# A change to a kernel

A Trainium2 kernel in raw Bass. Each change is traced through the code before it is run; then its result is given, and at the end why.

## The inputs

From the reference program:

~~~python
kernel_name = 'mk_xattn_ffn_d1_seqx_r4_8e2e26'
~~~

The reference program's inputs, by name, type and shape:

~~~text
x: float32 [4, 512, 256]
ctx_768: float32 [4, 512, 192]
L0_xattn_Wq: float32 [256, 256]
L0_xattn_bq: float32 [256]
L0_xattn_Wk: float32 [192, 256]
L0_xattn_bk: float32 [256]
L0_xattn_Wv: float32 [192, 256]
L0_xattn_bv: float32 [256]
L0_ffn_Wr: float32 [8, 256]
L0_ffn_W1: float32 [8, 1024, 256]
L0_ffn_b1: float32 [8, 1024]
L0_ffn_W2: float32 [8, 256, 1024]
L0_ffn_b2: float32 [8, 256]
~~~

## The kernel

This version passes the check below. Parts that the changes do not touch are left out, as marked.

~~~python
from contextlib import ExitStack
import concourse.bass as bass
from concourse import mybir
F32 = mybir.dt.float32
F16 = mybir.dt.float16
BF16 = mybir.dt.bfloat16
I32 = mybir.dt.int32
ALU = mybir.AluOpType
ACT = mybir.ActivationFunctionType
AX = mybir.AxisListType
P = 128
B, LQ, D = 4, 512, 256
LK, TXT = 512, 192
E, M = 8, 1024
EPS = 1e-5
SCALE = float(D) ** -0.5
QT = LQ // P
KT = LK // P
NT = B * QT
DC = D // P
MC = M // P
TXT2 = TXT - P
N = NT * P
ROW = D + 4
TR = 2 * P
REGION = TR + N
TILES = (2 * N + E * (TR - 1)) // TR
UNITS = 2 * E
RING = 3
XR = 2
QUARTERS = 4
MQ = MC // QUARTERS
def projection_order():
    def steps(name, b, count):
        return [(name, b, k) for k in range(count)]
    order = steps("k", 0, DC) + steps("v", 0, KT) + steps("xt", 0, DC) + steps("q", 0, DC)
    for b in range(B):
        if b:
            order += steps("x2t", b - 1, DC) + steps("logits", b - 1, 1)
        if b + 1 < B:
            order += steps("k", b + 1, DC) + steps("xt", b + 1, DC) + steps("v", b + 1, KT) + steps("q", b + 1, DC)
        if b:
            order += steps("rank", b - 1, 1)
    order += steps("x2t", B - 1, DC) + steps("logits", B - 1, 1) + steps("rank", B - 1, 1)
    return {use: n for n, use in enumerate(order)}
def taken_by_vector(use, n):
    return use[0] == "rank" or (use[0] in ("v", "q") and n % 2 == 1)
def build(nc, x, ctxT, Wq, bq, Wk, bk, Wv, bv, WrT, W1T, b1, W2T, b2, rows, out):
    uses = projection_order()
    with ExitStack() as ctx:
        def psum(name, shape, dt=F32):
            return ctx.enter_context(nc.psum_tensor(name, shape, dt))
        def sem(name):
            return ctx.enter_context(nc.semaphore(name))
        def sb(name, shape, dt=F32, scope=ctx):
            return scope.enter_context(nc.sbuf_tensor(name, shape, dt))
        w1h = sb("w1h", [P, E, DC * M], F16)
        w1l = sb("w1l", [P, E, DC * M], F16)
        w2h = sb("w2h", [P, E, MC * D], F16)
        w2l = sb("w2l", [P, E, MC * D], F16)
        ident = sb("ident", [P, P])
        before = sb("before", [P, P], BF16)
        ones = sb("ones", [P, P], BF16)
        half = sb("half", [P, NT])
        rank8 = sb("rank8", [P, QT, E])
        token = sb("token", [P, NT])
        lane = sb("lane", [P, 2])
        spare = sb("spare", [P, 2])
        b1_sb = sb("b1_sb", [P, E, MC])
        steps = sb("steps", [P, N // TR])
        tile_no = sb("tile_no", [P, TILES])
        expert_no = sb("expert_no", [P, E])
        none = sb("none", [P, E])
        sq = sb("sq", [P, UNITS, 2])
        total = sb("total", [P, UNITS, 2])
        bound = sb("bound", [P, UNITS, 2])
        power = sb("power", [P, UNITS, 2], I32)
        up = sb("up", [P, UNITS, 2], I32)
        down = sb("down", [P, UNITS, 2], I32)
        undo = sb("undo", [P, E])
        warm = sb("warm", [P, 2])
        base = sb("base", [P, E])
# ... lines 83 to 88 left out
        def sa(name, shape, dt=F32):
            return sb(name, shape, dt, attn)
# ... lines 91 to 137 left out
        def sm(name, shape, dt=F32):
            return sb(name, shape, dt, moe)
        g = sm("g", [P, MC, TR])
        b2_sb = sm("b2_sb", [P, E, D])
        xt = sm("xt", [P, XR, 2, ROW])
# ... lines 143 to 152 left out
        proj = [psum(f"proj{i}", [P, 512]) for i in range(2)]
# ... lines 154 to 168 left out
        prep = sem("prep")
        consts = sem("consts")
        bqs_ready = sem("bqs_ready")
        b1q_ready = sem("b1q_ready")
        proj_full = sem("proj_full")
        proj_free = [sem(f"proj_free{i}") for i in range(2)]
        stats1_ready = sem("stats1_ready")
        stats2_ready = sem("stats2_ready")
        ln_var = sem("ln_var")
        ln_rstd = sem("ln_rstd")
        xn_ready = sem("xn_ready")
        ln2_var = sem("ln2_var")
        ln2_rstd = sem("ln2_rstd")
        xn2_ready = sem("xn2_ready")
        bv_added = sem("bv_added")
        s_full = sem("s_full")
        max_ready = sem("max_ready")
        p_ready = sem("p_ready")
        t_full = sem("t_full")
        pt_ready = sem("pt_ready")
        inv_ready = sem("inv_ready")
        o_full = sem("o_full")
        x2_ready = sem("x2_ready")
        lz_ready = sem("lz_ready")
        ez_ready = sem("ez_ready")
        chosen_ready = sem("chosen_ready")
        gate_ready = sem("gate_ready")
        sent = [sem(f"sent{i}") for i in range(2)]
        staged_in = [sem(f"staged_in{i}") for i in range(RING)]
        squared = sem("squared")
        summed = sem("summed")
        scale_ready = sem("scale_ready")
        high_ready = sem("high_ready")
        low_ready = sem("low_ready")
        chain = sem("chain")
        tables_ready = sem("tables_ready")
        spare_set = sem("spare_set")
        stored = sem("stored")
        added = sem("added")
        xt_in = [sem(f"xt_in{i}") for i in range(XR)]
        half_done = sem("half_done")
        turned = sem("turned")
        xs_ready = sem("xs_ready")
        h_full = sem("h_full")
        g_ready = sem("g_ready")
        gs_ready = sem("gs_ready")
        y_full = sem("y_full")
        y_ready = sem("y_ready")
        xs_high = sem("xs_high")
# ... lines 218 to 221 left out
        def bank_of(*use):
            return proj[uses[use] % 2]
        def unit_tiles(u):
            e = u // 2
            return (w1h[:, e, :], w1l[:, e, :]) if u % 2 == 0 else (w2h[:, e, :], w2l[:, e, :])
        def wait_rows(eng, t, slot):
            eng.wait_ge(xt_in[slot], t * (16 // XR) + (16 - slot * (16 // XR)))
        block = ctx.enter_context(nc.Block())
        @block.sync
        def _(sp):
            def load_unit(u):
                if u >= RING:
                    sp.wait_ge(low_ready, u - RING + 1)
                src = W1T[u // 2] if u % 2 == 0 else W2T[u // 2]
                c = DC if u % 2 == 0 else MC
                sp.dma_start(staged[:, u % RING, :].rearrange("p (c n) -> p c n", c=c),
                             src.rearrange("(c p) n -> p c n", p=P)).then_inc(staged_in[u % RING], 16)
            def load_ctx(b):
                if b:
                    sp.wait_ge(proj_full, uses["v", b - 1, KT - 1] + 1)
                sp.dma_start(ctx_sb[:, 0, :], ctxT[b, 0:P, :]).then_inc(ctx_in, 16)
                sp.dma_start(ctx_sb[0:TXT2, 1, :], ctxT[b, P:TXT, :]).then_inc(ctx_in, 16)
# ... lines 244 to 254 left out
            load_ctx(1)
            for u in range(RING, UNITS):
                if u % QT == 1 and u // QT + 1 < B:
                    load_ctx(u // QT + 1)
# ... lines 259 to 262 left out
            sp.wait_ge(stored, 16 * B)
            sp.wait_ge(low_ready, UNITS - 1)
            def load_rows(t, slot):
                if not isinstance(t, int) or t >= XR:
                    sp.wait_ge(half_done, t * 2 - (2 * XR - 2))
                first = sp.value_load(row_of[0:1, bass.ds(t, 1)], min_val=0, max_val=E * REGION - TR)
                sp.dma_start(xt[:, slot, :, :],
                             rows[bass.ds(first, TR), :].rearrange("(h p) d -> p h d", p=P)).then_inc(xt_in[slot], 16)
            load_rows(0, 0)
            load_rows(1, 1)
            sp.dma_start(b2_sb[:], b2.partition_broadcast(P)).then_inc(b2_in, 16)
            load_rows(2, 0)
            with sp.Fori(XR + 1, TILES - 1, XR) as t:
                for k in range(XR):
                    load_rows(t + k, (k + 1) % XR)
            sp.wait_ge(spare_set, 16)
            sp.wait_ge(added, 32 * TILES)
        @block.gpsimd
        def _(pool):
            nc.gpsimd.memset(ident[:], 0.0).then_inc(prep, 1)
            nc.gpsimd.memset(ones[:], 1.0).then_inc(prep, 1)
            nc.gpsimd.memset(send[0][:], 0.0).then_inc(prep, 1)
            nc.gpsimd.memset(half[:], -0.5)
            nc.gpsimd.memset(none[:], 0.0)
            nc.gpsimd.memset(sq[:], 0.0)
            nc.gpsimd.memset(warm[:], 0.0)
            pool.wait_ge(prep, 3)
            nc.gpsimd.affine_select(out=ident[:], in_=ident[:], compare_op=ALU.not_equal, fill=1.0, base=0,
                                    pattern=[[-1, P]], channel_multiplier=1)
            nc.gpsimd.affine_select(out=before[:], in_=ones[:], compare_op=ALU.is_gt, fill=0.0, base=0,
                                    pattern=[[1, P]], channel_multiplier=-1)
            exact = dict(allow_small_or_imprecise_dtypes=True)
            nc.gpsimd.iota(rank8[:], pattern=[[0, QT], [-1, E]], base=E, channel_multiplier=0, **exact)
            nc.gpsimd.iota(token[:], pattern=[[P, NT]], base=0, channel_multiplier=1, **exact)
            nc.gpsimd.iota(steps[:], pattern=[[TR, N // TR]], base=0, channel_multiplier=0, **exact)
            nc.gpsimd.iota(tile_no[:], pattern=[[1, TILES]], base=0, channel_multiplier=0, **exact)
            nc.gpsimd.iota(expert_no[:], pattern=[[1, E]], base=0, channel_multiplier=0, **exact)
            nc.gpsimd.iota(lane[:], pattern=[[P, 2]], base=0, channel_multiplier=1, **exact)
            nc.gpsimd.iota(spare[:], pattern=[[P, 2]], base=N, channel_multiplier=1, **exact)
            nc.gpsimd.iota(base[:], pattern=[[REGION, E]], base=TR, channel_multiplier=0, **exact).then_inc(consts, 1)
            for e in range(E):
                pool.dma_start(rows[e * REGION:e * REGION + TR, :].rearrange("(h p) d -> p h d", p=P),
                               send[0][:, 0:2, :]).then_inc(zeros_set, 16)
            pool.dma_start(out[N:N + TR, :].rearrange("(h p) d -> p h d", p=P),
                           send[0][:, 0:2, 0:D]).then_inc(spare_set, 16)
            pool.wait_ge(b_in, 48)
            def rsqrt(which, b, var, done):
                pool.wait_ge(var, b + 1)
                nc.gpsimd.tensor_tensor(rstd[:, which, b * QT:(b + 1) * QT], vare[:, which, b * QT:(b + 1) * QT],
                                        half[:, b * QT:(b + 1) * QT], ALU.pow).then_inc(done, 1)
            def add_all(u):
                pool.wait_ge(squared, u + 1)
                nc.gpsimd.partition_all_reduce(total[:, u, :], sq[:, u, :], P, bass.bass_isa.ReduceOp.add).then_inc(summed, 1)
            def add_bv(b):
                pool.wait_ge(xn_ready, b + 1)
                for q in range(QT):
                    nc.gpsimd.tensor_tensor(x_sb[:, b % 2, q, :], x_sb[:, b % 2, q, :], bv_sb[:], ALU.add).then_inc(bv_added, 1)
            def send_rows(b, k):
                pool.wait_ge(gate_ready, b + 1)
                for q in range(QT):
                    pool.indirect_dma_start(out=rows, out_offset=bass.IndirectOffsetOnAxis(ap=place[:, b, k, q:q + 1], axis=0),
                                            in_=send[b % 2][:, q, :], in_offset=None).then_inc(sent[b % 2], 16)
            pool.wait_ge(b1q_ready, 1)
            rsqrt(0, 0, ln_var, ln_rstd)
            add_bv(0)
            for b in range(B - 1):
                add_all(QT * b)
                if b >= 2:
                    send_rows(b - 2, 0)
                rsqrt(0, b + 1, ln_var, ln_rstd)
                add_all(QT * b + 1)
                if b >= 2:
                    send_rows(b - 2, 1)
                add_bv(b + 1)
                add_all(QT * b + 2)
                rsqrt(1, b, ln2_var, ln2_rstd)
                add_all(QT * b + 3)
            add_all(UNITS - 4)
            send_rows(B - 3, 0)
            send_rows(B - 3, 1)
            rsqrt(1, B - 1, ln2_var, ln2_rstd)
            add_all(UNITS - 3)
            send_rows(B - 2, 0)
            add_all(UNITS - 2)
            send_rows(B - 2, 1)
            send_rows(B - 1, 0)
            add_all(UNITS - 1)
            send_rows(B - 1, 1)
            pool.wait_ge(stored, 16 * B)
            pool.wait_ge(spare_set, 16)
            def scatter(t, u):
                if not isinstance(t, int) or t:
                    pool.wait_ge(added, t * 32)
                for r in range(2):
                    pool.wait_ge(y_ready, t * 2 + (r + 1))
                    pool.sem_inc(half_done, 1)
                    pool.indirect_dma_start(out=out, out_offset=bass.IndirectOffsetOnAxis(ap=idx[:, u, r:r + 1], axis=0),
                                            in_=y2[:, u, r, :], in_offset=None, compute_op=ALU.add).then_inc(added, 16)
            scatter(0, 0)
            with pool.Fori(1, TILES - 1, 2) as t:
                for k in range(2):
                    scatter(t + k, (k + 1) % 2)
        @block.tensor
        def _(pe):
            pe.wait_ge(wk_in, 32)
            def begin(use):
                n = uses[use]
                if n >= 2:
                    pe.wait_ge(proj_free[n % 2], n // 2)
                return proj[n % 2]
            def taken(use):
                pe.wait_ge(proj_free[uses[use] % 2], uses[use] // 2 + 1)
            part = [P, TXT2]
            def keys(b):
                pe.wait_ge(ctx_in, 32 * (b + 1))
                for c in range(DC):
                    bank = begin(("k", b, c))
                    for t in range(2):
                        i = nc.tensor.matmul(bank[:, 0:LK], wk_sb[0:part[t], t, c * P:(c + 1) * P],
                                             ctx_sb[0:part[t], t, :], start=(t == 0), stop=(t == 1))
                    i.then_inc(proj_full, 1)
            def values(b):
                for k in range(KT):
                    bank = begin(("v", b, k))
                    for t in range(2):
                        i = nc.tensor.matmul(bank[:, 0:D], ctx_sb[0:part[t], t, k * P:(k + 1) * P],
                                             wv_sb[0:part[t], t, :], start=(t == 0), stop=(t == 1))
                    i.then_inc(proj_full, 1)
            def turn_rows(name, b, src):
                for c in range(DC):
                    bank = begin((name, b, c))
                    for q in range(QT):
                        i = nc.tensor.transpose(bank[:, q * P:(q + 1) * P], src[:, q, c * P:(c + 1) * P], ident[:])
                    i.then_inc(proj_full, 1)
            def turn_x(b):
                pe.wait_ge(xn_ready, b + 1)
                turn_rows("xt", b, xn)
            def queries(b):
                taken(("xt", b, 0))
                taken(("xt", b, 1))
                for c in range(DC):
                    bank = begin(("q", b, c))
                    for t in range(DC):
                        i = nc.tensor.matmul(bank[:, 0:LQ], wq_sb[:, t, c * P:(c + 1) * P], normT[:, t, :],
                                             start=(t == 0), stop=(t == DC - 1))
                    i.then_inc(proj_full, 1)
            def scores(b, q):
                n = QT * b + q
                if q == 0:
                    taken(("q", b, 0))
                    taken(("q", b, 1))
                if n >= 2:
                    pe.wait_ge(p_ready, n - 1)
                for c in range(DC):
                    i = nc.tensor.matmul(s_ps[n % 2][:, 0:LK], qT[:, c, q * P:(q + 1) * P], kT[:, c, :],
                                         start=(c == 0), stop=(c == DC - 1))
                i.then_inc(s_full, 1)
            def turn_probs(b, q):
                n = QT * b + q
                pe.wait_ge(p_ready, n + 1)
                if n >= 2:
                    pe.wait_ge(pt_ready, n - 1)
                for k in range(KT):
                    i = nc.tensor.transpose(t_ps[n % 2][:, k * P:(k + 1) * P], probs[:, n % 2, k * P:(k + 1) * P], ident[:])
                i.then_inc(t_full, 1)
            def attend(b, q):
                n = QT * b + q
                pe.wait_ge(pt_ready, n + 1)
                if n >= 2:
                    pe.wait_ge(x2_ready, n - 1)
                for k in range(KT):
                    i = nc.tensor.matmul(o_ps[n % 2][:, 0:D], probsT[:, n % 2, k, :], v_sb[:, k, :],
                                         start=(k == 0), stop=(k == KT - 1))
                i.then_inc(o_full, 1)
            def turn_normal(b):
                pe.wait_ge(xn2_ready, b + 1)
                turn_rows("x2t", b, send[b % 2])
            def logits(b):
                bank = begin(("logits", b, 0))
                taken(("x2t", b, 0))
                taken(("x2t", b, 1))
                for q in range(QT):
                    for c in range(DC):
                        i = nc.tensor.matmul(bank[:, q * E:(q + 1) * E], normT[:, c, q * P:(q + 1) * P],
                                             wr_sb[:, c, :], start=(c == 0), stop=(c == DC - 1))
                i.then_inc(proj_full, 1)
            def ranks(b):
                bank = begin(("rank", b, 0))
                pe.wait_ge(chosen_ready, b + 1)
                m = chosen[:].rearrange("p q e -> p (q e)")
                n = QT * E
                nc.tensor.matmul(bank[:, 0:n], before[:], m, start=True, stop=False, skip_group_check=True)
                for k in range(1, QT):
                    nc.tensor.matmul(bank[:, k * E:n], ones[:], m[:, 0:n - k * E], start=False, stop=False,
                                     skip_group_check=True)
                for k in range(QT):
                    i = nc.tensor.matmul(bank[:, n:n + E], ones[:], m[:, k * E:(k + 1) * E], start=False,
                                         stop=(k == QT - 1), skip_group_check=True)
                i.then_inc(proj_full, 1)
            keys(0)
            pe.wait_ge(w_in, 48)
            values(0)
            pe.wait_ge(consts, 1)
            turn_x(0)
            queries(0)
            pe.wait_ge(wr_in, 16)
            for b in range(B):
                last = b == B - 1
                scores(b, 0)
                scores(b, 1)
                if b:
                    turn_normal(b - 1)
                turn_probs(b, 0)
                scores(b, 2)
                if b:
                    logits(b - 1)
                turn_probs(b, 1)
                attend(b, 0)
                scores(b, 3)
                turn_probs(b, 2)
                attend(b, 1)
                if not last:
                    keys(b + 1)
                turn_probs(b, 3)
                attend(b, 2)
                if not last:
                    turn_x(b + 1)
                else:
                    ranks(b - 1)
                attend(b, 3)
                if not last:
                    values(b + 1)
                    queries(b + 1)
                    if b:
                        ranks(b - 1)
            turn_normal(B - 1)
            logits(B - 1)
            ranks(B - 1)
            pe.wait_ge(tables_ready, 1)
            def turn_tile(t, slot):
                wait_rows(pe, t, slot)
                for c in range(DC):
                    for r in range(2):
                        i = nc.tensor.transpose(xT_ps[:, c * TR + r * P:c * TR + (r + 1) * P],
                                                xt[:, slot, r, c * P:(c + 1) * P], ident[:])
                i.then_inc(turned, 1)
            def hidden(t, e):
                pe.wait_ge(xs_ready, t + 1)
                for m in range(MC):
                    k = 0
                    for w, r in ((w1h, xh), (w1h, xl), (w1l, xh)):
                        for c in range(DC):
                            at = c * M + m * P
                            i = nc.tensor.matmul(h_ps[m // MQ][:, (m % MQ) * TR:(m % MQ + 1) * TR],
                                                 w[:, bass.ds(e, 1), at:at + P].rearrange("p a n -> p (a n)"),
                                                 r[:, c, :], start=(k == 0), stop=(k == 3 * DC - 1))
                            k += 1
                    if m % MQ == MQ - 1:
                        i.then_inc(h_full, 1)
            def second(t, e):
                for chunks in (range(0, MC - MQ), range(MC - MQ, MC)):
                    for r in range(2):
                        if chunks[0] == 0 and (not isinstance(t, int) or t):
                            pe.wait_ge(y_ready, t * 2 + (r - 1))
                        for m in chunks:
                            if r == 0 and m % MQ == 0:
                                pe.wait_ge(gs_ready, t * QUARTERS + (m // MQ + 1))
                            parts = ((gh, w2h), (gh, w2l), (gl, w2h))
                            for k, (l, w) in enumerate(parts):
                                i = nc.tensor.matmul(y_ps[r][:, 0:D], l[:, m, r * P:(r + 1) * P],
                                                     w[:, bass.ds(e, 1), m * D:(m + 1) * D].rearrange("p a n -> p (a n)"),
                                                     start=(m == 0 and k == 0), stop=(m == MC - 1 and k == 2))
                        if chunks[-1] == MC - 1:
                            i.then_inc(y_full, 1)
            def tile(t, nxt):
                e = pe.value_load(expert_of[0:1, bass.ds(t, 1)], min_val=0, max_val=E - 1)
                hidden(t, e)
                if nxt is not None:
                    turn_tile(t + 1, nxt)
                second(t, e)
            turn_tile(0, 0)
            pe.wait_ge(low_ready, UNITS)
            tile(0, 1)
            tile(1, 0)
# ... lines 547 to 551 left out
        def _(act):
# ... lines 553 to 556 left out
            act.wait_ge(bk_in, 16)
            def take(use, out_ap, in_ap, bias=None, scale=1.0):
                n = uses[use]
                if taken_by_vector(use, n):
                    return
                act.wait_ge(proj_full, n + 1)
                if bias is None:
                    nc.scalar.activation(out_ap, in_ap, ACT.Copy, scale=scale).then_inc(proj_free[n % 2], 1)
                else:
                    nc.scalar.activation(out_ap, in_ap, ACT.Identity, bias=bias, scale=scale).then_inc(proj_free[n % 2], 1)
            def soft(b, q):
                n = QT * b + q
                act.wait_ge(max_ready, n + 1)
                if n >= 2:
                    act.wait_ge(t_full, n - 1)
                nc.scalar.activation(probs[:, n % 2, :], s_ps[n % 2][:, 0:LK], ACT.Exp, bias=negmax[:, n:n + 1],
                                     accum_out=rowsum[:, n:n + 1]).then_inc(p_ready, 1)
            def take_turned(b, q):
                n = QT * b + q
                act.wait_ge(t_full, n + 1)
                if n >= 2:
                    act.wait_ge(o_full, n - 1)
                nc.scalar.activation(probsT[:, n % 2, :, :].rearrange("p a b -> p (a b)"), t_ps[n % 2][:],
                                     ACT.Copy).then_inc(pt_ready, 1)
            def square(u):
                act.wait_ge(staged_in[u % RING], 16 * (u // RING + 1))
                nc.scalar.activation(unit_tiles(u)[1].bitcast(BF16), staged[:, u % RING, :], ACT.Square,
                                     accum_out=sq[:, u, 0:1]).then_inc(squared, 1)
            def high(u):
                act.wait_ge(scale_ready, u + 1)
                nc.scalar.activation(unit_tiles(u)[0], staged[:, u % RING, :], ACT.Copy,
                                     scale=up[:, u, 0:1].bitcast(F32)).then_inc(high_ready, 1)
            def exps(b):
                act.wait_ge(lz_ready, b + 1)
                nc.scalar.activation(ez[:], less_top[:], ACT.Exp).then_inc(ez_ready, 1)
            def keys(b):
                for c in range(DC):
                    take(("k", b, c), kT[:, c, :], bank_of("k", b, c)[:, 0:LK], bias=bk_sb[:, c:c + 1])
            def values(b):
                for k in range(KT):
                    take(("v", b, k), v_sb[:, k, :], bank_of("v", b, k)[:, 0:D])
            def queries(b):
                for c in range(DC):
                    take(("q", b, c), qT[:, c, :], bank_of("q", b, c)[:, 0:LQ], bias=bqs_sb[:, c:c + 1], scale=SCALE)
            def turned_rows(name, b):
                for c in range(DC):
                    take((name, b, c), normT[:, c, :], bank_of(name, b, c)[:])
            def store(b):
                act.wait_ge(x2_ready, QT * (b + 1))
                if b:
                    act.wait_ge(stored, 16 * b)
                act.dma_start(out[b * LQ:(b + 1) * LQ, :].rearrange("(t p) d -> p t d", p=P),
                              x_sb[:, b % 2, :, :]).then_inc(stored, 16)
            def load_x(b):
                act.wait_ge(xn2_ready, b - 1)
                act.wait_ge(stored, 16 * (b - 1))
                act.dma_start(x_sb[:, b % 2, :, :], x[b].rearrange("(t p) d -> p t d", p=P)).then_inc(x_in[b % 2], 16)
# ... lines 614 to 617 left out
            queries(0)
            act.wait_ge(consts, 1)
            def take_logits(b):
                take(("logits", b, 0), lg[:].rearrange("p a b -> p (a b)"), bank_of("logits", b, 0)[:, 0:QT * E])
# ... lines 622 to 668 left out
            def gelu_table():
                nc.scalar.activation(warm[:, 1:2], warm[:, 0:1], ACT.Gelu).then_inc(warmed, 1)
# ... lines 671 to 673 left out
            def gelus(t):
                e = act.value_load(expert_of[0:1, bass.ds(t, 1)], min_val=0, max_val=E - 1)
                for s in range(QUARTERS):
                    act.wait_ge(h_full, t * QUARTERS + (s + 1))
                    for m in range(s * MQ, (s + 1) * MQ):
                        i = nc.scalar.activation(g[:, m, :], h_ps[s][:, (m % MQ) * TR:(m % MQ + 1) * TR], ACT.Gelu,
                                                 bias=b1_sb[:, bass.ds(e, 1), m:m + 1].rearrange("p a n -> p (a n)"),
                                                 scale=down[:, bass.ds(e * 2, 1), 0:1].rearrange("p a n -> p (a n)").bitcast(F32))
                    i.then_inc(g_ready, 1)
# ... lines 683 to 689 left out
        def _(dve):
            links = [0]
            def link(ins):
                links[0] += 1
                ins.then_inc(chain, 1)
                dve.wait_ge(chain, links[0])
            def set_out():
                dve.wait_ge(b_in, 48)
                dve.wait_ge(consts, 1)
                nc.vector.tensor_scalar(bqs_sb[:], bq_sb[:], SCALE, None, ALU.mult).then_inc(bqs_ready, 1)
                link(nc.vector.tensor_tensor(b1q[:], b1_sb[:], b1_sb[:], ALU.mult))
                link(nc.vector.tensor_scalar(b1q[:], b1q[:], 4.0, None, ALU.mult))
                nc.vector.tensor_reduce(sq[:].rearrange("p (e k) c -> p e k c", k=2)[:, :, 0, 1], b1q[:], AX.X,
                                        ALU.add).then_inc(b1q_ready, 1)
                link(nc.vector.tensor_copy(nextrow[:, 0, :], base[:]))
            def take(use, out_ap, in_ap, *ops):
                n = uses[use]
                if not taken_by_vector(use, n):
                    return
                dve.wait_ge(proj_full, n + 1)
                if ops:
                    nc.vector.tensor_scalar(out_ap, in_ap, *ops).then_inc(proj_free[n % 2], 1)
                else:
                    nc.vector.tensor_copy(out_ap, in_ap).then_inc(proj_free[n % 2], 1)
            def aggregate(which, b, ready, done):
                dve.wait_ge(ready, QT * (b + 1))
                for q in range(QT):
                    i = nc.vector.bn_aggr(mv[:, which, QT * b + q, :], stats[:, which, QT * b + q, :])
                link(i)
                tiles = slice(QT * b, QT * (b + 1))
                nc.vector.tensor_scalar(vare[:, which, tiles], mv[:, which, tiles, 1], EPS, None, ALU.add).then_inc(done, 1)
            def normal(which, b, q, dst, src):
                n = QT * b + q
                return nc.vector.tensor_scalar(dst, src, mv[:, which, n, 0:1], rstd[:, which, n:n + 1],
                                               ALU.subtract, ALU.mult)
            def ln1_moments(b):
                dve.wait_ge(x_in[b % 2], 16 * (b // 2 + 1))
                for q in range(QT):
                    nc.vector.bn_stats(stats[:, 0, QT * b + q, :], x_sb[:, b % 2, q, :]).then_inc(stats1_ready, 1)
                aggregate(0, b, stats1_ready, ln_var)
            def ln1_apply(b):
                dve.wait_ge(ln_rstd, b + 1)
                if b:
                    dve.wait_ge(proj_full, uses["xt", b - 1, 1] + 1)
                for q in range(QT):
                    i = normal(0, b, q, xn[:, q, :], x_sb[:, b % 2, q, :])
                i.then_inc(xn_ready, 1)
            def ln2_apply(b):
                dve.wait_ge(ln2_rstd, b + 1)
                if b >= 2:
                    dve.wait_ge(sent[b % 2], 32 * QT * (b // 2))
                if b == 0:
                    dve.wait_ge(zeros_set, 16 * E)
                    dve.wait_ge(spare_set, 16)
                for q in range(QT):
                    i = normal(1, b, q, send[b % 2][:, q, 0:D], x_sb[:, b % 2, q, :])
                i.then_inc(xn2_ready, 1)
            def row_max(b, q):
                n = QT * b + q
                dve.wait_ge(s_full, n + 1)
                nc.vector.tensor_reduce(negmax[:, n:n + 1], s_ps[n % 2][:, 0:LK], AX.X, ALU.max,
                                        negate=True).then_inc(max_ready, 1)
            def invert(b, q):
                n = QT * b + q
                dve.wait_ge(p_ready, n + 1)
                nc.vector.reciprocal(rowinv[:, n:n + 1], rowsum[:, n:n + 1]).then_inc(inv_ready, 1)
            def residual(b, q):
                n = QT * b + q
                dve.wait_ge(inv_ready, n + 1)
                dve.wait_ge(o_full, n + 1)
                dve.wait_ge(bv_added, n + 1)
                nc.vector.scalar_tensor_tensor(out=x_sb[:, b % 2, q, :], in0=o_ps[n % 2][:, 0:D], scalar=rowinv[:, n:n + 1],
                                               in1=x_sb[:, b % 2, q, :], op0=ALU.mult, op1=ALU.add).then_inc(x2_ready, 1)
                dve.wait_ge(x2_ready, n + 1)
                nc.vector.bn_stats(stats[:, 1, n, :], x_sb[:, b % 2, q, :]).then_inc(stats2_ready, 1)
            def scale(u):
                dve.wait_ge(summed, u + 1)
                nc.vector.tensor_scalar(bound[:, u, 0:1], total[:, u, 0:1], 2.0, 2.0 ** -100, ALU.mult, ALU.max)
                link(nc.vector.scalar_tensor_tensor(out=bound[:, u, 1:2], in0=total[:, u, 0:1], scalar=4.0 * D,
                                                    in1=total[:, u, 1:2], op0=ALU.mult, op1=ALU.add))
                link(nc.vector.tensor_scalar(power[:, u, :], bound[:, u, :].bitcast(I32), 24, None, ALU.logical_shift_right))
                link(nc.vector.tensor_scalar(down[:, u, :], power[:, u, :], 2.0 ** 23, 49 * 2.0 ** 23, ALU.mult, ALU.add))
                nc.vector.tensor_scalar(up[:, u, :], power[:, u, :], -2.0 ** 23, 205 * 2.0 ** 23, ALU.mult,
                                        ALU.add).then_inc(scale_ready, 1)
            def low(u):
                dve.wait_ge(high_ready, u + 1)
                hi, lo = unit_tiles(u)
                nc.vector.scalar_tensor_tensor(out=lo, in0=staged[:, u % RING, :], scalar=up[:, u, 0:1].bitcast(F32),
                                               in1=hi, op0=ALU.mult, op1=ALU.subtract).then_inc(low_ready, 1)
            def wide(a):
                return a.unsqueeze(2).to_broadcast([P, QT, E])
            def route_logits(b):
                n = uses["logits", b, 0]
                dve.wait_ge(proj_free[n % 2], n // 2 + 1)
                link(nc.vector.tensor_reduce(top[:], lg[:], AX.X, ALU.max))
                nc.vector.tensor_tensor(less_top[:], lg[:], wide(top[:]), ALU.subtract).then_inc(lz_ready, 1)
            def route_first(b):
                dve.wait_ge(lz_ready, b + 1)
                link(nc.vector.scalar_tensor_tensor(out=first_at[:], in0=less_top[:], scalar=0.0, in1=rank8[:],
                                                    op0=ALU.is_equal, op1=ALU.mult))
                link(nc.vector.tensor_reduce(first8[:], first_at[:], AX.X, ALU.max))
                link(nc.vector.tensor_tensor(first_one[:], rank8[:], wide(first8[:]), ALU.is_equal))
            def route_second(b):
                dve.wait_ge(ez_ready, b + 1)
                nc.vector.tensor_reduce(first_exp[:], ez[:], AX.X, ALU.max)
                link(nc.vector.scalar_tensor_tensor(out=others[:], in0=first_one[:], scalar=-2.0,
                                                    in1=ez[:], op0=ALU.mult, op1=ALU.add))
                link(nc.vector.tensor_reduce(second_exp[:], others[:], AX.X, ALU.max))
                link(nc.vector.tensor_tensor(second_at[:], others[:], wide(second_exp[:]), ALU.is_equal))
                link(nc.vector.tensor_tensor(second_at[:], second_at[:], rank8[:], ALU.mult))
                link(nc.vector.tensor_reduce(second8[:], second_at[:], AX.X, ALU.max))
                link(nc.vector.tensor_tensor(second_one[:], rank8[:], wide(second8[:]), ALU.is_equal))
                nc.vector.tensor_tensor(chosen[:], first_one[:], second_one[:], ALU.add).then_inc(chosen_ready, 1)
            def route_gates(b):
                to = send[b % 2]
                link(nc.vector.tensor_tensor(exp_sum[:], first_exp[:], second_exp[:], ALU.add))
                link(nc.vector.reciprocal(exp_inv[:], exp_sum[:]))
                nc.vector.tensor_tensor(to[:, :, D], first_exp[:], exp_inv[:], ALU.mult)
                nc.vector.tensor_tensor(to[:, :, D + 1], second_exp[:], exp_inv[:], ALU.mult)
                nc.vector.tensor_copy(to[:, :, D + 2], first8[:])
                nc.vector.tensor_copy(to[:, :, D + 3], token[:, QT * b:QT * (b + 1)])
            def route_places(b):
                n = uses["rank", b, 0]
                bank = proj[n % 2]
                dve.wait_ge(proj_full, n + 1)
                ahead = nextrow[:, b, :].unsqueeze(1).to_broadcast([P, QT, E])
                link(nc.vector.tensor_tensor(next_at[:], bank[:, 0:QT * E].rearrange("p (q e) -> p q e", e=E), ahead, ALU.add))
                nc.vector.tensor_tensor(nextrow[:, b + 1, :], bank[:, QT * E:QT * E + E], nextrow[:, b, :],
                                        ALU.add).then_inc(proj_free[n % 2], 1)
                nc.vector.tensor_tensor(place_of[:, 0], next_at[:], first_one[:], ALU.mult)
                link(nc.vector.tensor_tensor(place_of[:, 1], next_at[:], second_one[:], ALU.mult))
                link(nc.vector.tensor_reduce(place_sum[:], place_of[:], AX.X, ALU.add))
                nc.vector.tensor_copy(place[:, b, :, :], place_sum[:]).then_inc(gate_ready, 1)
            def keys(b):
                for c in range(DC):
                    take(("k", b, c), kT[:, c, :], bank_of("k", b, c)[:, 0:LK], bk_sb[:, c:c + 1], None, ALU.add)
            def values(b, chunks=range(KT)):
                for k in chunks:
                    take(("v", b, k), v_sb[:, k, :], bank_of("v", b, k)[:, 0:D])
            def queries(b):
                for c in range(DC):
                    take(("q", b, c), qT[:, c, :], bank_of("q", b, c)[:, 0:LQ], bq_sb[:, c:c + 1], SCALE, ALU.add, ALU.mult)
            ln1_moments(0)
            set_out()
            dve.wait_ge(bk_in, 16)
            keys(0)
            ln1_apply(0)
            values(0)
            queries(0)
            for b in range(B):
                u = QT * b
                row_max(b, 0)
                if b >= 2:
                    route_places(b - 2)
                row_max(b, 1)
                if b:
                    low(u - 2)
                row_max(b, 2)
                invert(b, 0)
                scale(u)
                if b:
                    low(u - 1)
                    route_logits(b - 1)
                residual(b, 0)
                row_max(b, 3)
                invert(b, 1)
                if b + 1 < B:
                    ln1_moments(b + 1)
                    keys(b + 1)
                    ln1_apply(b + 1)
                    residual(b, 1)
                    if b:
                        route_first(b - 1)
                    scale(u + 1)
                    invert(b, 2)
                    invert(b, 3)
                    low(u)
                    residual(b, 2)
                    residual(b, 3)
                    values(b + 1, (0, 1))
                    aggregate(1, b, stats2_ready, ln2_var)
                    values(b + 1, (2, 3))
                    scale(u + 2)
                    if b:
                        route_second(b - 1)
                        route_gates(b - 1)
                    ln2_apply(b)
                    queries(b + 1)
                    low(u + 1)
                    scale(u + 3)
            residual(B - 1, 1)
            route_first(B - 2)
            route_second(B - 2)
            invert(B - 1, 2)
            invert(B - 1, 3)
            route_gates(B - 2)
            residual(B - 1, 2)
            route_places(B - 2)
            residual(B - 1, 3)
            aggregate(1, B - 1, stats2_ready, ln2_var)
            scale(UNITS - 3)
            ln2_apply(B - 1)
            low(UNITS - 4)
            scale(UNITS - 2)
            route_logits(B - 1)
            route_first(B - 1)
            route_second(B - 1)
            route_gates(B - 1)
            route_places(B - 1)
            low(UNITS - 3)
            low(UNITS - 2)
            scale(UNITS - 1)
            dve.wait_ge(gate_ready, B)
            def per_tile(a):
                return a.unsqueeze(2).to_broadcast([P, TILES, E])
            def per_expert(a):
                return a.unsqueeze(1).to_broadcast([P, TILES, E])
# ... lines 907 to 910 left out
            link(nc.vector.tensor_tensor(below, count.unsqueeze(2).to_broadcast([P, E, N // TR]),
                                         steps[:].unsqueeze(1).to_broadcast([P, E, N // TR]), ALU.is_gt))
            link(nc.vector.tensor_reduce(tiles, below, AX.X, ALU.add))
            link(nc.vector.tensor_tensor_scan(last, tiles, none[:], 0.0, ALU.add, ALU.add))
            link(nc.vector.tensor_tensor(first, last, tiles, ALU.subtract))
            link(nc.vector.tensor_tensor(product, per_tile(tile_no[:]), per_expert(last), ALU.is_ge))
            link(nc.vector.tensor_reduce(ended, product, AX.X, ALU.add))
            link(nc.vector.tensor_scalar(mine, ended, float(E - 1), None, ALU.min))
            nc.vector.tensor_copy(expert_of[:], mine)
# ... lines 920 to 937 left out
            def take_tile(t):
                dve.wait_ge(turned, t + 1)
                src = xT_ps[:].rearrange("p (c n) -> p c n", c=DC)
                nc.vector.tensor_copy(xh[:], src).then_inc(xs_high, 1)
                dve.wait_ge(xs_high, t + 1)
                nc.vector.tensor_tensor(xl[:], src, xh[:], ALU.subtract).then_inc(xs_ready, 1)
            def split(t, s, e):
                dve.wait_ge(g_ready, t * QUARTERS + (s + 1))
                m = slice(s * MQ, (s + 1) * MQ)
                by = up[:, bass.ds(e * 2, 1), 1:2].rearrange("p a n -> p (a n)").bitcast(F32)
                nc.vector.tensor_scalar(gh[:, m, :], g[:, m, :], by, None, ALU.mult).then_inc(g_high, 1)
                dve.wait_ge(g_high, t * QUARTERS + (s + 1))
                nc.vector.scalar_tensor_tensor(out=gl[:, m, :], in0=g[:, m, :], scalar=by, in1=gh[:, m, :],
                                               op0=ALU.mult, op1=ALU.subtract).then_inc(gs_ready, 1)
            def mark(t, u, slot):
# ... lines 953 to 958 left out
                nc.vector.scalar_tensor_tensor(out=gates[:, 1, :], in0=choice, scalar=rank, in1=second,
                                               op0=ALU.not_equal, op1=ALU.mult).then_inc(marked, 1)
                nc.vector.tensor_scalar(moved[:, 0, :], lane[:], again[:, bass.ds(t, 1)], None, ALU.is_lt).then_inc(marked, 1)
                nc.vector.tensor_tensor(moved[:, 1, :], spare[:], token_no, ALU.subtract).then_inc(marked, 1)
                dve.wait_ge(marked, t * 6 + 4)
                nc.vector.tensor_tensor(gates[:, 2, :], gates[:, 0, :], gates[:, 1, :], ALU.add).then_inc(marked, 1)
                nc.vector.tensor_tensor(moved[:, 2, :], moved[:, 0, :], moved[:, 1, :], ALU.mult).then_inc(marked, 1)
                dve.wait_ge(marked, t * 6 + 6)
                nc.vector.tensor_tensor(idx[:, u, :], moved[:, 2, :], token_no, ALU.add)
            def result(t, u, r, e):
                dve.wait_ge(y_full, t * 2 + (r + 1))
                nc.vector.scalar_tensor_tensor(out=y1[:, r, :], in0=y_ps[r][:, 0:D], scalar=undo[:, bass.ds(e, 1)],
                                               in1=b2_sb[:, bass.ds(e, 1), :].rearrange("p a n -> p (a n)"),
                                               op0=ALU.mult, op1=ALU.add).then_inc(y_biased, 1)
                dve.wait_ge(y_biased, t * 2 + (r + 1))
                nc.vector.tensor_scalar(y2[:, u, r, :], y1[:, r, :], gates[:, 2, r:r + 1], None, ALU.mult).then_inc(y_ready, 1)
            def tile(t, u, nxt):
                e = dve.value_load(expert_of[0:1, bass.ds(t, 1)], min_val=0, max_val=E - 1)
                for s in range(QUARTERS):
                    split(t, s, e)
                if nxt:
                    take_tile(t + 1)
                mark(t, u, u)
                for r in range(2):
                    result(t, u, r, e)
# ... lines 984 to 991 left out
def kernel(x, ctx_768, L0_xattn_Wq, L0_xattn_bq, L0_xattn_Wk, L0_xattn_bk, L0_xattn_Wv, L0_xattn_bv,
# ... lines 993 to 996 left out
    def lay(a, *axes):
        a = np.asarray(a)
        return np.ascontiguousarray(a.transpose(*axes) if axes else a)
# ... lines 1000 to 1015 left out
    args = [nc.dram_tensor(n, a.shape, mybir.dt.from_np(a.dtype), kind="ExternalInput").ap() for n, a in arrays.items()]
    out = nc.dram_tensor("out", (N + TR, D), F32, kind="ExternalOutput").ap()
    rows = nc.dram_tensor("rows", (E * REGION, ROW), F32).ap()
# ... lines 1019 to 1022 left out
~~~

## The check

Each version is built for the chip and then run in the instruction-level simulator with its race detector on. The run must end, and the outputs must be finite and agree with the reference within bounds. A version can fail by a data race, a semaphore race, a deadlock, NaN or inf, wrong values, a read of memory that it has not written, or a refusal by the build. The simulator fills memory that was never written with NaN and refuses most reads of bytes that still belong to an earlier tile.

## Change 1, to the kernel above

~~~diff
--- before.py
+++ after.py
@@ -35,13 +35,17 @@
         return [(name, b, k) for k in range(count)]
     order = steps("k", 0, DC) + steps("v", 0, KT) + steps("xt", 0, DC) + steps("q", 0, DC)
     for b in range(B):
+        u = QT * b
         if b:
-            order += steps("x2t", b - 1, DC) + steps("logits", b - 1, 1)
+            order += steps("sum", u - 1, 1) + steps("x2t", b - 1, DC) + steps("logits", b - 1, 1)
+        order += steps("sum", u, 1)
         if b + 1 < B:
-            order += steps("k", b + 1, DC) + steps("xt", b + 1, DC) + steps("v", b + 1, KT) + steps("q", b + 1, DC)
+            order += steps("k", b + 1, DC) + steps("sum", u + 1, 1) + steps("xt", b + 1, DC)
+            order += steps("v", b + 1, KT) + steps("sum", u + 2, 1) + steps("q", b + 1, DC)
         if b:
             order += steps("rank", b - 1, 1)
-    order += steps("x2t", B - 1, DC) + steps("logits", B - 1, 1) + steps("rank", B - 1, 1)
+    order += steps("sum", UNITS - 3, 1) + steps("x2t", B - 1, DC) + steps("sum", UNITS - 2, 1)
+    order += steps("logits", B - 1, 1) + steps("rank", B - 1, 1) + steps("sum", UNITS - 1, 1)
     return {use: n for n, use in enumerate(order)}
 def taken_by_vector(use, n):
     return use[0] == "rank" or (use[0] in ("v", "q") and n % 2 == 1)
@@ -61,6 +65,7 @@
         ident = sb("ident", [P, P])
         before = sb("before", [P, P], BF16)
         ones = sb("ones", [P, P], BF16)
+        ones32 = sb("ones32", [P, P])
         half = sb("half", [P, NT])
         rank8 = sb("rank8", [P, QT, E])
         token = sb("token", [P, NT])
@@ -196,7 +201,6 @@
         sent = [sem(f"sent{i}") for i in range(2)]
         staged_in = [sem(f"staged_in{i}") for i in range(RING)]
         squared = sem("squared")
-        summed = sem("summed")
         scale_ready = sem("scale_ready")
         high_ready = sem("high_ready")
         low_ready = sem("low_ready")
@@ -282,6 +286,7 @@
             nc.gpsimd.memset(ident[:], 0.0).then_inc(prep, 1)
             nc.gpsimd.memset(ones[:], 1.0).then_inc(prep, 1)
             nc.gpsimd.memset(send[0][:], 0.0).then_inc(prep, 1)
+            nc.gpsimd.memset(ones32[:], 1.0)
             nc.gpsimd.memset(half[:], -0.5)
             nc.gpsimd.memset(none[:], 0.0)
             nc.gpsimd.memset(sq[:], 0.0)
@@ -310,9 +315,6 @@
                 pool.wait_ge(var, b + 1)
                 nc.gpsimd.tensor_tensor(rstd[:, which, b * QT:(b + 1) * QT], vare[:, which, b * QT:(b + 1) * QT],
                                         half[:, b * QT:(b + 1) * QT], ALU.pow).then_inc(done, 1)
-            def add_all(u):
-                pool.wait_ge(squared, u + 1)
-                nc.gpsimd.partition_all_reduce(total[:, u, :], sq[:, u, :], P, bass.bass_isa.ReduceOp.add).then_inc(summed, 1)
             def add_bv(b):
                 pool.wait_ge(xn_ready, b + 1)
                 for q in range(QT):
@@ -322,32 +324,22 @@
                 for q in range(QT):
                     pool.indirect_dma_start(out=rows, out_offset=bass.IndirectOffsetOnAxis(ap=place[:, b, k, q:q + 1], axis=0),
                                             in_=send[b % 2][:, q, :], in_offset=None).then_inc(sent[b % 2], 16)
-            pool.wait_ge(b1q_ready, 1)
             rsqrt(0, 0, ln_var, ln_rstd)
             add_bv(0)
             for b in range(B - 1):
-                add_all(QT * b)
                 if b >= 2:
                     send_rows(b - 2, 0)
                 rsqrt(0, b + 1, ln_var, ln_rstd)
-                add_all(QT * b + 1)
                 if b >= 2:
                     send_rows(b - 2, 1)
                 add_bv(b + 1)
-                add_all(QT * b + 2)
                 rsqrt(1, b, ln2_var, ln2_rstd)
-                add_all(QT * b + 3)
-            add_all(UNITS - 4)
             send_rows(B - 3, 0)
             send_rows(B - 3, 1)
             rsqrt(1, B - 1, ln2_var, ln2_rstd)
-            add_all(UNITS - 3)
-            send_rows(B - 2, 0)
-            add_all(UNITS - 2)
-            send_rows(B - 2, 1)
-            send_rows(B - 1, 0)
-            add_all(UNITS - 1)
-            send_rows(B - 1, 1)
+            for b in range(B - 2, B):
+                send_rows(b, 0)
+                send_rows(b, 1)
             pool.wait_ge(stored, 16 * B)
             pool.wait_ge(spare_set, 16)
             def scatter(t, u):
@@ -459,6 +451,10 @@
                     i = nc.tensor.matmul(bank[:, n:n + E], ones[:], m[:, k * E:(k + 1) * E], start=False,
                                          stop=(k == QT - 1), skip_group_check=True)
                 i.then_inc(proj_full, 1)
+            def add_all(u):
+                pe.wait_ge(squared, u + 1)
+                bank = begin(("sum", u, 0))
+                nc.tensor.matmul(bank[:, 0:2], ones32[:], sq[:, u, :], start=True, stop=True).then_inc(proj_full, 1)
             keys(0)
             pe.wait_ge(w_in, 48)
             values(0)
@@ -466,11 +462,14 @@
             turn_x(0)
             queries(0)
             pe.wait_ge(wr_in, 16)
+            pe.wait_ge(b1q_ready, 1)
             for b in range(B):
                 last = b == B - 1
+                u = QT * b
                 scores(b, 0)
                 scores(b, 1)
                 if b:
+                    add_all(u - 1)
                     turn_normal(b - 1)
                 turn_probs(b, 0)
                 scores(b, 2)
@@ -479,6 +478,7 @@
                 turn_probs(b, 1)
                 attend(b, 0)
                 scores(b, 3)
+                add_all(u)
                 turn_probs(b, 2)
                 attend(b, 1)
                 if not last:
@@ -486,18 +486,23 @@
                 turn_probs(b, 3)
                 attend(b, 2)
                 if not last:
+                    add_all(u + 1)
                     turn_x(b + 1)
                 else:
                     ranks(b - 1)
                 attend(b, 3)
                 if not last:
                     values(b + 1)
+                    add_all(u + 2)
                     queries(b + 1)
                     if b:
                         ranks(b - 1)
+            add_all(UNITS - 3)
             turn_normal(B - 1)
+            add_all(UNITS - 2)
             logits(B - 1)
             ranks(B - 1)
+            add_all(UNITS - 1)
             pe.wait_ge(tables_ready, 1)
             def turn_tile(t, slot):
                 wait_rows(pe, t, slot)
@@ -763,7 +768,10 @@
                 dve.wait_ge(x2_ready, n + 1)
                 nc.vector.bn_stats(stats[:, 1, n, :], x_sb[:, b % 2, q, :]).then_inc(stats2_ready, 1)
             def scale(u):
-                dve.wait_ge(summed, u + 1)
+                n = uses["sum", u, 0]
+                dve.wait_ge(proj_full, n + 1)
+                nc.vector.tensor_copy(total[:, u, :], proj[n % 2][:, 0:2]).then_inc(proj_free[n % 2], 1)
+                dve.wait_ge(proj_free[n % 2], n // 2 + 1)
                 nc.vector.tensor_scalar(bound[:, u, 0:1], total[:, u, 0:1], 2.0, 2.0 ** -100, ALU.mult, ALU.max)
                 link(nc.vector.scalar_tensor_tensor(out=bound[:, u, 1:2], in0=total[:, u, 0:1], scalar=4.0 * D,
                                                     in1=total[:, u, 1:2], op0=ALU.mult, op1=ALU.add))
@@ -843,6 +851,7 @@
                     route_places(b - 2)
                 row_max(b, 1)
                 if b:
+                    scale(u - 1)
                     low(u - 2)
                 row_max(b, 2)
                 invert(b, 0)
@@ -876,7 +885,6 @@
                     ln2_apply(b)
                     queries(b + 1)
                     low(u + 1)
-                    scale(u + 3)
             residual(B - 1, 1)
             route_first(B - 2)
             route_second(B - 2)
~~~

### Trace

1. The diff, hunk by hunk.
- `projection_order`: adds uses `("sum", u, 0)`. This shifts `n`, the bank `proj[n % 2]`, the `proj_full`/`proj_free` counts and the `taken_by_vector` parity.
- New SBUF tensor `ones32`, [128, 128] fp32.
- Semaphore `summed` removed.
- Pool: `memset(ones32, 1.0)` with no increment.
- Pool `add_all` removed, with its wait on `squared`.
- Pool loses `wait_ge(b1q_ready, 1)`; the `send_rows` calls keep their order.
- PE `add_all(u)`: a matmul of `ones32` with `sq[:, u, :]` into `bank[:, 0:2]`, incrementing `proj_full`.
- PE gains the `b1q_ready` wait and the `add_all` calls.
- DVE `scale(u)`: copies PSUM to `total`, increments `proj_free`, waits on it.
- DVE: `scale(u - 1)` is added after `row_max(b, 1)`; `scale(u + 3)` is removed.

2. The new numbering, against PE issue order.
- Prologue: k0 0-1, v0 2-5, xt0 6-7, q0 8-9.
- b=0: sum0 10, k1 11-12, sum1 13, xt1 14-15, v1 16-19, sum2 20, q1 21-22.
- b=1: sum3 23, x2t0 24-25, logits0 26, sum4 27, k2 28-29, sum5 30, xt2 31-32, v2 33-36, sum6 37, q2 38-39, rank0 40.
- b=2: sum7 41, x2t1 42-43, logits1 44, sum8 45, k3 46-47, sum9 48, xt3 49-50, v3 51-54, sum10 55, q3 56-57, rank1 58.
- b=3: sum11 59, x2t2 60-61, logits2 62, sum12 63, rank2 64.
- Tail: sum13 65, x2t3 66-67, sum14 68, logits3 69, rank3 70, sum15 71.
PE issues `add_all(u-1)`, `turn_normal`, `logits`, `add_all(u)`, `keys`, `add_all(u+1)`, `turn_x`, `values`, `add_all(u+2)`, `queries`, `ranks`, and the tail in the listed order. All 16 sums appear once and the orders agree.

3. Does each `proj_free` increment come in bank order? `begin` waits `proj_free[n % 2] >= n // 2` before use n, so use n is produced only after use n-2 was freed. Sum0 (n=10) waits for 5; its copy makes 6; DVE waits `n // 2 + 1` = 6. Use 12 is not produced before 6, so only the copy can meet that wait. Sum15 (n=71): PE waits 35, DVE waits 36. The wait also orders the `total` write before its same-engine reads.

4. Does each use have exactly one taker? `taken_by_vector` omits "sum", but the printed ACT `take` callers cover k, v, q, xt, x2t and logits only, and `scale` does not use `take`. Both engines compute the v/q parity from the same `uses`. DVE order for b=1: scale3 23, scale4 27, scale5 30, v 33, v 35, scale6 37, q 39, then `route_places(0)` 40, scale7 41. It is monotone. In the tail: 64, 65, 68, 70, 71. Each of scale 0 to 15 is called once.

5. Are the new operands legal and written? An fp32 matmul with K=128, M=128, N=2 and `start=True` fits one bank and overwrites; every output partition holds the column sums, as the all-reduce gave. `ones32` is written on Pool before the `iota` that increments `consts`, and PE waits `consts >= 1` before `turn_x(0)`. `ident`'s `affine_select` reaches PE through the same increment, and both write each core's own partitions. For `sq`: column 0 comes through `squared`, column 1 of even units through `b1q_ready`, odd units keep the memset zero under `consts`. `ones32` adds 512 bytes per partition; the total cannot be formed because the allocations are left out.

6. The removed Pool waits. `rsqrt` waits on `ln_var`, `add_bv` on `xn_ready` and `b_in`, `send_rows` on `gate_ready`. None reads `sq`, `b1q` or `total`. `route_gates` writes are on DVE before `route_places` increments `gate_ready`, unchanged.

7. Does removing `scale(u + 3)` drop an ordering? It held DVE behind `squared`. The later readers `low` and `high` keep their own waits. `up`, `down`, `total` are per unit and written once.

8. Deadlock question: PE now blocks on ACT's `square(u)`, and `scale(u)` on PE. The ACT call order (lines 622 to 668, 671 to 673) is left out and unchanged by the diff, so only constraints can be derived.
Staging: `load_unit(u)` waits `low_ready >= u - 2`, so `square(u)` follows `low(u-3)`, which follows `high(u-3)`.
- `add_all(0)` after `scores(0,3)`: needs square0, loaded with no wait. `scale(0)` comes before `residual(0,0)`; `attend(0,2)` needs that later. No cycle from printed lines.
- `add_all(1)`, n=13, needs use 11 freed by ACT (keys1). `scale(1)` follows `residual(0,1)`. `turn_x(1)` use 15 needs 13 freed; DVE reaches `scale(1)` without needing later PE work.
- `add_all(2)`, n=20, needs use 18 (even, ACT). DVE takes 17, 19, then scale2. `queries` use 22 needs 20 freed; DVE's `aggregate` needs only residuals. Consistent.
- `add_all(3)` needs square3, after `low(0)`, which DVE runs before `residual(0,2)`.
- `add_all(4)` needs `low(1)`, end of DVE b=0. `add_all(5)` needs `low(2)`, after scale3. `add_all(6)` needs `low(3)`. All precede.

9. The moved `scale(u+3)`. In the old code it ended trip b and needed no PE work of trip b+1. Now it needs `row_max(b+1, 1)`, `scores(b+1, 0..1)`, `queries(b+1)`, hence ACT's take of q(b+1) (use 22 for b=0) before `high(u+3)` on ACT. If ACT issues `high(3)` ahead of `queries(1)`, the cycle closes. DVE runs `queries(b+1)`, `low(u+1)`, then the old `scale(u+3)`, and `low(u+3)` comes only after `row_max(b+1, 2)`; this placement leaves room for `high(u+3)` in the next trip. PE also needs square3 before `turn_probs(1,0)`, while old DVE needed square3 before `row_max(1,0)`, so square3 precedes `soft(1,0)` on ACT. `scale(3)` now follows `row_max(1,1)`, which needs `scores(1,1)`, n=5, waiting `p_ready >= 4`, all from b=0. So `high(3)` may stand before `soft(1,0)`. Only the position against `queries(b+1)` stays unseen.

10. Other ACT constraints. `scale(u)` now follows `scores(b,3)`, which waits for `soft(b,1)`, and `attend(b,0)`, needing `take_turned(b,0)`; for b≥1 also the x2t takes. `high(u)` must stand after these on ACT. `square(u)` must precede `take_turned(b,2)`; old DVE needed it before `row_max(b,3)`. `high(u+1)` must follow ACT's keys(b+1) take; `high(u+2)` its xt and v takes up to use 18. Old `low(u+1)` at the trip's end needs `high(u+1)`, and `low(u+2)` is next trip. `square(u+2)` needs `low(u-1)`, early. These lines are not printed.

11. The tail. `add_all(13)` follows `attend(3,3)`; `scale(13)` precedes `ln2_apply(3)`, which `turn_normal(3)` needs. `add_all(14)` needs `low(11)` and use 66 freed by ACT; `scale(14)` precedes `route_logits(3)`, and logits 69 needs 67. `add_all(15)` needs `low(12)`, done before `scale(14)`. ACT must place square14 before the logits3 take, which old DVE order required too, and `high(14)` after take 66.

12. Weighing. Numbering, bank parity and counts agree on PE and DVE, and no printed line closes a cycle. The remaining risks are a deadlock through the unprinted ACT order, then a race on `ones32`, then SBUF space. The riskiest new access is the PSUM read in `scale`, closed by `dve.wait_ge(proj_full, n + 1)`, with reuse closed by the wait in `begin`. The forecast is a pass.

Verdict before the run: it passes the check (chance of passing: 62 in 100).

### Result

The version failed with a data race.

~~~text
RaceCondition: Single-core race (core 0)
READ(half) without proper synchronization with prior op WRITE(half) which is Pool instruction #9, but this READ is only synchronized with Pool instructions through #7.
Prior Instruction I-212 :  PL Memset out=[dt.float32@half_set:[[16, 128], [1, 16]]] mode=Const constant=3204448256 
Current Instruction I-240 :  PL TensorTensor wait:S[ln_var]>=1 out=[dt.float32@rstd_set:[[32, 128], [1, 4]]] in=[dt.float32@vare_set:[[32, 128], [1, 4]], dt.float32@half_set:[[16, 128], [1, 4]]] op=AluOpType.pow  update:S[ln_rstd]++1
~~~

## Trying a fix

The message has `rsqrt(0, 0, ...)` on Pool reading `half`, which Pool instruction #9, the memset to -0.5, wrote; the read is ordered only after Pool instructions through #7. `pool.wait_ge(prep, 3)` counts only the memsets of `ident`, `ones` and `send[0]`; those of `ones32` and `half` follow without an increment. The wait on `ln_var` adds nothing, since `ln1_moments(0)` comes before the `consts` wait in `set_out`. The removed `pool.wait_ge(b1q_ready, 1)` carried the order: DVE raised `b1q_ready` after waiting for `consts`, raised by Pool's last `iota`. Step 6 missed `half`. A repair has to make Pool wait for its own memset; waiting on `consts` at the deleted line does so directly and covers every later `rsqrt`, without tying Pool again to `b1q`, which it no longer reads.

~~~diff
--- before.py
+++ after.py
@@ -325,4 +325,5 @@
                     pool.indirect_dma_start(out=rows, out_offset=bass.IndirectOffsetOnAxis(ap=place[:, b, k, q:q + 1], axis=0),
                                             in_=send[b % 2][:, q, :], in_offset=None).then_inc(sent[b % 2], 16)
+            pool.wait_ge(consts, 1)
             rsqrt(0, 0, ln_var, ln_rstd)
             add_bv(0)
~~~

The `iota` that raises `consts` follows the memset of `half` on Pool, and the earlier version relied on the same increment through DVE. Pool issues that `iota` before the new wait, so no cycle arises, and no count or space changes. No other printed Pool read depended on the lost wait. The remaining risk is a second fault: a deadlock through the left-out activation order, chiefly `high(u + 3)` against `queries(b + 1)`. A pass is more likely than not. Chance of passing: 77 in 100.

The patched version passed the check.

The run confirms that one wait cures the race; nothing else changed, and the version was not run on a chip. The wait also covers the `iota` instructions, as the old wait did through DVE. By the printed lines, a `then_inc(prep, 1)` on the `half` memset, with the Pool wait raised to `prep` >= 4, would order the read too; that was not tried. "`b1q`, which it no longer reads" is false: the removed `add_all` read `sq`, not `b1q`.

## Why change 1 failed

By the message, the check asks for a semaphore between this Pool write and the later Pool read; queue position does not count. Before the change, the wait on `b1q_ready` supplied it through DVE.

Harm on a chip is not settled. Both operands start at partition 0, so each Q7 core reads what it wrote; the stale reads that the Trainium skill, GPSIMD Engine Reference, reports are across different cores.

The trace in hindsight. Step 6 reached the removed `b1q_ready` wait and closed it with "None reads `sq`, `b1q` or `total`." It assumed the wait guarded only the data named by its semaphore. It never listed the inputs of `rsqrt`, of which `half` is written on Pool with no increment. Step 5 traced `consts` to PE for `ones32` and `sq` but not back to Pool.

The use numbers and counts of steps 2 to 4 recount correctly. Step 11 was wrong that the old DVE order required square14 before ACT's logits3 take: the old `scale(UNITS - 2)` stood after `ln2_apply(B - 1)` and held back `route_logits(B - 1)`, which follows that take, so no printed wait forced the order; this slip did not cause the failure. Step 12 left this race out of its remaining risks and wrongly forecast a pass. The risks it ranked (a deadlock through ACT's order, a race on `ones32`, SBUF space) did not arise: the patched version keeps those lines unchanged and passes.

To carry over. When a raw Bass change removes or moves a semaphore wait, follow what the incrementing engine had itself waited on, and check every operand, read or written, of the instructions behind the wait, including constants written earlier on the same engine's queue with no increment.
